# A change to a kernel

A Trainium2 kernel in raw Bass. Each change is traced through the code before it is run; then its result is given, and at the end why.

## The inputs

From the reference program:

~~~python
kernel_name = 'mk_xattn_ffn_d4_seqx_r8_9ecff3'
~~~

The reference program's inputs, by name, type and shape:

~~~text
x: float32 [16, 64, 128]
ctx_1024: float32 [16, 64, 128]
fside_1x16xSxS2_0: float32 [1, 16, 64, 64]
mask_BxS2_if0: int32 [16, 64]
mask_Bx1xSxS2_ik1: int32 [16, 1, 64, 64]
L0_xattn_Wq: float32 [128, 128]
L0_xattn_bq: float32 [128]
L0_xattn_Wk: float32 [128, 128]
L0_xattn_bk: float32 [128]
L0_xattn_Wv: float32 [128, 128]
L0_xattn_bv: float32 [128]
L0_xattn_Wo: float32 [128, 128]
L0_xattn_bo: float32 [128]
L0_ffn_gate_w: float32 [128, 8]
L0_ffn_gate_b: float32 [8]
L0_ffn_rw1: float32 [8, 128, 256]
L0_ffn_rb1: float32 [8, 256]
L0_ffn_rw2: float32 [8, 128, 256]
L0_ffn_rb2: float32 [8, 256]
L0_ffn_rw3: float32 [8, 256, 128]
L0_ffn_rb3: float32 [8, 128]
L0_ffn_sw1: float32 [2, 128, 256]
L0_ffn_sb1: float32 [2, 256]
L0_ffn_sw2: float32 [2, 128, 256]
L0_ffn_sb2: float32 [2, 256]
L0_ffn_sw3: float32 [2, 256, 128]
L0_ffn_sb3: float32 [2, 128]
L1_xattn_wqg: float32 [128]
L1_xattn_bqg: float32 [128]
L1_xattn_wkg: float32 [128]
L1_xattn_bkg: float32 [128]
L1_xattn_wvg: float32 [128]
L1_xattn_bvg: float32 [128]
L1_xattn_wql: float32 [128]
L1_xattn_bql: float32 [128]
L1_xattn_wkl: float32 [128]
L1_xattn_bkl: float32 [128]
L1_xattn_wvl: float32 [128]
L1_xattn_bvl: float32 [128]
L1_xattn_wp: float32 [128]
L1_xattn_bp: float32 [128]
L1_ffn_weight_q: int8 [128, 128]
L1_ffn_weight_scale: float32 [128]
L1_ffn_bias: float32 [128]
L2_xattn_Wk: float32 [128, 128]
L2_xattn_bk: float32 [128]
L2_xattn_Wv: float32 [128, 128]
L2_xattn_bv: float32 [128]
L2_xattn_Wq: float32 [128, 128]
L2_xattn_bq: float32 [128]
L2_xattn_Woff: float32 [80, 128]
L2_xattn_boff: float32 [80]
L2_xattn_Wo: float32 [128, 128]
L2_xattn_bo: float32 [128]
L2_ffn_scores: float32 [512, 8]
L2_ffn_expert_weights: float32 [512, 2]
L2_ffn_expert_indices: int32 [512, 2]
L2_ffn_w1: float32 [8, 128, 512]
L2_ffn_w2: float32 [8, 512, 128]
L2_ffn_bias: float32 [128]
L3_xattn_W_q: float32 [128, 128]
L3_xattn_b_q: float32 [128]
L3_xattn_W_k: float32 [128, 128]
L3_xattn_b_k: float32 [128]
L3_xattn_W_v: float32 [128, 128]
L3_xattn_b_v: float32 [128]
L3_xattn_W_o: float32 [128, 128]
L3_xattn_b_o: float32 [128]
L3_ffn_w_gate: float32 [384, 128]
L3_ffn_w_up: float32 [384, 128]
L3_ffn_w_down: float32 [128, 384]
~~~

## The kernel

This version passes the check below. Parts that the changes do not touch are left out, as marked.

~~~python
from contextlib import ExitStack
import numpy as np
import concourse.bass as bass
from concourse import mybir
P = 128
B, S, D = 16, 64, 128
T = B * S
NT = T // P
H, HD = 16, 8
NK = 5
NE, NSH, TOPK, FH = 8, 2, 2, 256
T2 = 512
# ... lines 13 to 21 left out
ROWS = ["L0_xattn_bv", "L0_xattn_bo", "L1_xattn_wqg", "L1_xattn_wql", "L1_xattn_bqg", "L1_xattn_bql",
# ... lines 23 to 27 left out
NC_EXP = len(COLS)
MATS = ["L0_xattn_Wq", "L0_xattn_Wk", "L0_xattn_Wv", "L0_xattn_Wo",
        "L2_xattn_Wk", "L2_xattn_Wv", "L2_xattn_Wq", "L2_xattn_Wo",
        "L3_xattn_W_q", "L3_xattn_W_k", "L3_xattn_W_v", "L3_xattn_W_o"]
NQ = NE + NSH
C_ID = 0
C_HM = C_ID + P
C_NEGM = C_HM + 4
C_REF = C_NEGM + 1
C_IOTA = C_REF + S
C_ONES = C_IOTA + NE
C_END = C_ONES + 64
# ... lines 40 to 49 left out
    for par in range(2):
        for h2 in range(2):
# ... lines 52 to 63 left out
def over(ap, axis, n):
    wide = ap.unsqueeze(axis)
    shape = list(wide.shape)
    shape[axis] = n
    return wide.broadcast_to(shape)
def build(nc, A, out):
    ctx = ExitStack()
    with ctx:
        def sb(name, shape, dt=F32):
            return ctx.enter_context(nc.sbuf_tensor(name, shape, dt))
        def sem(name):
            return ctx.enter_context(nc.semaphore(name))
        V, G, PE, AC = nc.vector, nc.gpsimd, nc.tensor, nc.scalar
        const = sb("const", [P, C_END])
        rows = sb("rows", [P, len(ROWS), D])
        cols = sb("cols", [P, NC_EXP + 4 * NQ + 2])
        mats = sb("mats", [P, len(MATS), D])
        woff = sb("woff", [P, 2, S])
        x_tm = sb("x_tm", [P, NT, D])
        h_tm = sb("h_tm", [P, NT, D])
        h_fm = sb("h_fm", [P, T])
        ctx_fm = sb("ctx_fm", [P, T])
        ctx_tm = sb("ctx_tm", [P, NT, D])
# ... lines 87 to 91 left out
        arena = sb("arena", [P, 10240])
        weights = sb("weights", [P, 8192])
        ps = ctx.enter_context(nc.psum_tensor("ps", [P, 8, 512], F32))
        def row(name):
            return rows[:, ROWS.index(name), :]
        def col(name):
            i = COLS.index(name)
            return cols[:, i:i + 1]
        def mat(name):
            return mats[:, MATS.index(name), :]
        ident = const[:, C_ID:C_ID + P]
        dve_chain, pool_chain = sem("dve_chain"), sem("pool_chain")
        chained = {"dve": 0, "pool": 0}
        def dve_link(ins):
            chained["dve"] += 1
            ins.then_inc(dve_chain, 1)
            V.wait_ge(dve_chain, chained["dve"])
        def dve_mark(ins):
            chained["dve"] += 1
            ins.then_inc(dve_chain, 1)
            return chained["dve"]
        def pool_link(ins):
            chained["pool"] += 1
            ins.then_inc(pool_chain, 1)
# ... lines 116 to 121 stand in the diff
        b3 = sb("b3", [NQ, D])
        gate_w = sb("gate_w", [P, NE])
        gate_b = sb("gate_b", [P, NE])
        w1 = weights[:, 0:NQ * FH].rearrange("p (e h) -> p e h", e=NQ)
        w2 = weights[:, NQ * FH:2 * NQ * FH].rearrange("p (e h) -> p e h", e=NQ)
        w3 = weights[:, 2 * NQ * FH:3 * NQ * FH].rearrange("p (e k d) -> p e k d", e=NQ, k=2)
        block = ctx.enter_context(nc.Block())
        first_mats = 4
# ... lines 130 to 152 stand in the diff
        def _(pool):
            G.memset(v4[:], 0.0).then_inc(cleared, 1)
        n_sub, n_fm = [0], [0]
# ... lines 156 to 173 stand in the diff
                    ins = V.bn_aggr(mv[:, j, :], stats[:, j, :])
                dve_link(ins)
                V.tensor_scalar(rstd[:], mv[:, :, 1], EPS, None, ALU.add).then_inc(stat_ready, 1)
                dve.wait_ge(std_ready, n + 1)
# ... lines 178 to 180 left out
                for j in range(ON_DVE):
                    ins = V.tensor_scalar(h_tm[:, j, :], x_tm[:, j, :], mv[:, j, 0:1], rstd[:, j:j + 1],
                                          ALU.subtract, ALU.mult)
                    if j == 3:
                        ins.then_inc(h_first, 1)
# ... lines 186 to 191 stand in the diff
                for j in range(ON_DVE, NT):
# ... lines 193 to 198 stand in the diff
                        AC.activation(h_fm[:, 512 * k:512 * k + 512], ps[:, 4 + k, :], ACT.Copy)\
                            .then_inc(hf_ready, 1)
            if feature_major:
                @block.tensor
                def _(pe):
                    if n == 0:
                        pe.wait_ge(const_in, 16)
# ... lines 206 to 218 left out
        def wait_h_tm(eng):
            eng.wait_ge(h_first, n_sub[0])
            eng.wait_ge(h_rest, 2 * n_sub[0])
        def wait_h_fm(eng, half=1):
            eng.wait_ge(hf_ready, 2 * n_fm[0] - 1 + half)
        k_fm = sb("k_fm", [P, T])
        q_fm = sb("q_fm", [P, T])
        o_fm = sb("o_fm", [P, T])
        SCALE = 1.0 / float(np.sqrt(np.float32(HD)))
        kx = kexp[:].rearrange("p (b h k) -> p b h k", b=B, h=4)
        vx = v4[:].rearrange("p (b c m) -> p b c m", b=B, c=8)
        l2buf = sb("l2buf", [P, 8192])
        bqs = sb("bqs", [P, 2])
        bias = arena[:, 8192:9216]
        masks = arena[:, 9216:9728].bitcast(I32).rearrange("p (j k) -> p j k", j=NT)
# ... lines 234 to 240 stand in the diff
            v_ps, v_sb, vx_ready, bq_ok = s("v_ps"), s("v_sb"), s("vx"), s("bq")
            vdup = work[:, 0:2048].rearrange("p (i b e) -> p i b e", i=4, b=4)
            nb = len(banks)
            def guard(t, width, scratch):
# ... lines 245 to 254 left out
            def expand_keys(dve):
                dve.wait_ge(k_sb, 2)
                for k in range(2):
                    src = over(k_fm[:, 512 * k:512 * k + 512].rearrange("p (b k) -> p b k", b=8), 2, 4)
                    hm = over(over(const[:, C_HM:C_HM + 4], 2, S), 1, 8)
                    ins = V.tensor_tensor(kx[:, 8 * k:8 * k + 8], src, hm, ALU.mult)
                ins.then_inc(kx_ready, 1)
            def evacuate(dve, g):
                dve.wait_ge(rows_in, 16)
                dve.wait_ge(v_ps, g + 1)
                V.tensor_tensor(vdup[:, g], ps[:, banks[g % nb], :].rearrange("p (b e) -> p b e", b=4),
                                over(row(bv), 1, 4), ALU.add).then_inc(v_sb, 1)
            def guard_values(dve, half):
                dve.wait_ge(v_sb, 4)
                guard(vdup[:, 2 * half:2 * half + 2].rearrange("p i b e -> p (i b e)"), 1024, work[:, 2048:5120])
                if half == 1:
                    V.sem_inc(v_sb, 1)
            def guard_keys(dve):
                dve.wait_ge(k_sb, 2)
                guard(k_fm[:], T, work[:, 2048:5120])
            def spread_values(act, parts=range(4)):
                act.wait_ge(v_sb, 5 if masked else 4)
                act.wait_ge(cleared, V4_CLEAR_AGAIN if masked else V4_CLEAR)
                for part in parts:
                    h2, par = part // 2, part % 2
                    r = slice(64 * h2, 64 * h2 + 64)
                    c0 = (par * 2 + h2) * HD
                    for g in range(4):
                        src = vdup[r, g].rearrange("p b (c h d) -> p b c h d", c=4, h=4)[:, :, :, par * 2 + h2, :]
                        dst = vx[r, 4 * g:4 * g + 4].rearrange("p b (c t) m -> p b c t m", t=2)[:, :, :, par, c0:c0 + HD]
                        ins = AC.activation(dst, src, ACT.Copy)
                    ins.then_inc(vx_ready, 1)
            @block.tensor
            def _(pe):
                ready(pe)
                if layer == "L0":
                    pe.wait_ge(ctxf_in, 16)
                    pe.wait_ge(mats0_in, 16)
                else:
                    pe.wait_ge(mats_in, 32)
                for k in range(0 if keys else 2):
                    PE.matmul(ps[:, 6 + k, :], mat(wk), ctx_fm[:, 512 * k:512 * k + 512],
                              start=True, stop=True).then_inc(k_ps, 1)
                if not keys:
                    pe.wait_ge(k_sb, 2)
                for g in range(4):
                    if g >= nb:
                        pe.wait_ge(v_sb, g - nb + 1)
                    for b in range(4):
                        for h2 in range(2):
                            ins = PE.matmul(ps[64 * h2:64 * h2 + 64, banks[g % nb], 128 * b:128 * b + 128],
                                            ctx_fm[:, (4 * g + b) * S:(4 * g + b + 1) * S], mat(wv),
                                            start=True, stop=True)
                    ins.then_inc(v_ps, 1)
            @block.scalar
            def _(act):
                ready(act)
                act.wait_ge(cols_in, 16)
                for k in range(0 if keys else 2):
# ... lines 314 to 323 stand in the diff
                dve.wait_ge(const_in, 16)
# ... lines 325 to 385 stand in the diff
                        if g >= 2:
                            pe.wait_ge(sc_ready, 4 * t + g - 1)
                        for b in range(2):
                            ins = PE.matmul(ps[64 * b:64 * b + 64, 2 * (t % 2) + g % 2, 256 * (g // 2):256 * (g // 2) + 256],
                                            q_fm[32 * g:32 * g + 32, t * P + 64 * b:t * P + 64 * b + 64],
                                            kx[32 * g:32 * g + 32, 2 * t + b].rearrange("p h k -> p (h k)"),
                                            start=True, stop=True)
# ... lines 393 to 398 stand in the diff
                        for c in range(4):
                            ins = PE.transpose(ps[:, 4 + k, 128 * c:128 * c + 128],
                                               prob[j % 3][:, (4 * k + c) * 128:(4 * k + c + 1) * 128], ident)
                        ins.then_inc(ptT_ready, 1)
                def weigh_values(j):
                    pe.wait_ge(pt_ready, 2 * j + 2)
                    if j == 0:
                        pe.wait_ge(vx_ready, 4)
# ... lines 407 to 419 left out
                for t in range(NT + 3):
# ... lines 421 to 428 left out
                    if 0 <= t - 3 < NT:
                        j = t - 3
                        pe.wait_ge(of_ready, j + 1)
                        if j >= 1:
                            pe.wait_ge(y_added, j)
# ... lines 434 to 436 left out
            def _(act):
                for t in range(NT + 2):
                    if t < NT:
                        act.wait_ge(sub_ready, t + 1)
                        AC.activation(prob[t % 3], prob[t % 3], ACT.Exp).then_inc(exp_ready, 1)
# ... lines 442 to 449 left out
            if masked:
                @block.gpsimd
                def _(pool):
                    wait_h_tm(pool)
                    pool.wait_ge(rows_in, 16)
                    pool_link(G.tensor_tensor(x_tm[:], x_tm[:], over(row(bo), 1, NT), ALU.add))
                    for j in range(NT):
                        pool.wait_ge(mx_ready, j + 1)
                        pr3 = prob[j % 3].rearrange("p (h k) -> p h k", h=H)
                        G.tensor_tensor(pr3, pr3, over(mx[:, j % 2], 2, S), ALU.subtract).then_inc(sub_ready, 1)
            @block.vector
            def _(dve):
                if masked:
                    dve.wait_ge(bm_ready, NT)
                for t in range(NT + 5):
                    if t < NT:
                        pr = prob[t % 3].rearrange("p (g h k) -> p g h k", g=4, h=4)
# ... lines 467 to 498 left out
                    if 0 <= t - 3 < NT:
                        j = t - 3
                        dve.wait_ge(o_ready, j + 1)
                        if masked:
                            dve_link(V.tensor_scalar(rb, ps[:, 6, 128:256], 1.0, None, ALU.max))
                            V.reciprocal(rb, rb).then_inc(rb_ready, 1)
                        else:
                            V.reciprocal(rb, ps[:, 6, 128:256]).then_inc(rb_ready, 1)
                        dve.wait_ge(rb_ready, j + 1)
# ... lines 508 to 513 stand in the diff
                        dve.wait_ge(y_added, t - 4)
# ... lines 515 to 522 stand in the diff
            lg_ps, gates_ok, gT_ps, gT_ok = s("logits"), s("gates"), s("gatesT"), s("gatesT_sb")
            shifted, powered = s("less_max"), s("exp")
            by_ps = s("bias_ps")
            up_ps, silu_ok, glu_ok, y_ps, y_added = s("up_ps"), s("silu"), s("glu"), s("y_ps"), s("y_added")
            lin_ps = s("lin_ps")
            lg = arena[:, 0:64].rearrange("p (j e) -> p j e", j=NT)
            pr = arena[:, 64:128].rearrange("p (j e) -> p j e", j=NT)
            t1 = arena[:, 128:192].rearrange("p (j e) -> p j e", j=NT)
            t2 = arena[:, 192:256].rearrange("p (j e) -> p j e", j=NT)
            first = arena[:, 256:320].rearrange("p (j e) -> p j e", j=NT)
            m8 = arena[:, 320:328]
            back = arena[:, 328:336]
            gates = arena[:, 336:336 + NT * NQ].rearrange("p (j e) -> p j e", j=NT)
# ... lines 536 to 578 stand in the diff
                dve_link(V.tensor_tensor(first, first, pr, ALU.mult))
                V.tensor_tensor(gates[:, :, 0:NE], lg, first, ALU.add).then_inc(gates_ok, 1)
            @block.tensor
# ... lines 582 to 587 stand in the diff
                            pe.wait_ge(silu_ok, 2 * (u - 1) + k + 1)
                        PE.matmul(ps[:, k, :], w1[:, e, P * k:P * k + P], h_fm[:, t], start=True, stop=True)\
                            .then_inc(up_ps, 1)
                    for k in range(2):
                        if u >= 1:
                            pe.wait_ge(glu_ok, 2 * (u - 1) + k + 1)
                        PE.matmul(ps[:, 2 + k, :], w2[:, e, P * k:P * k + P], h_fm[:, t], start=True, stop=True)\
                            .then_inc(lin_ps, 1)
                def down(u):
                    e, half = units[u]
                    pe.wait_ge(glu_ok, 2 * u + 2)
                    if u >= 2:
                        pe.wait_ge(y_added, u - 1)
                    for t in range(4):
                        for k in range(2):
# ... lines 603 to 614 stand in the diff
                                ins = PE.transpose(ps[0:NQ, 6 + k, P * j:P * j + P], gates[:, 4 * k + j, :], ident)
                            ins.then_inc(gT_ps, 1)
                        pe.wait_ge(gT_ok, 2)
                        for k in range(2):
                            for j in range(4):
                                ins = PE.matmul(ps[:, 6 + k, P * j:P * j + P],
# ... lines 621 to 624 left out
            def _(act):
                for u, (e, half) in enumerate(units):
                    for k in range(2):
                        act.wait_ge(up_ps, 2 * u + k + 1)
                        if u >= 1:
# ... lines 630 to 643 stand in the diff
                    for t in range(4):
                        j = 4 * half + t
                        ins = V.scalar_tensor_tensor(out=x_tm[:, j], in0=ps[:, 4 + u % 2, P * t:P * t + P],
                                                     scalar=gates[:, j, e:e + 1], in1=x_tm[:, j],
                                                     op0=ALU.mult, op1=ALU.add)
                    ins.then_inc(y_added, 1)
                for u, (e, half) in enumerate(units):
                    for k in range(2):
                        dve.wait_ge(lin_ps, 2 * u + k + 1)
                        dve.wait_ge(silu_ok, 2 * u + k + 1)
                        if u >= 2:
# ... lines 655 to 668 stand in the diff
                all_stats(range(4))
                accumulate(len(units) - 1)
                dve.wait_ge(y_added, len(units))
                all_stats(range(4, NT))
                V.sem_inc(x_done, 1)
        wn = sb("wn", [P, 9, P])
        wT = sb("wT", [P, 9, P])
        halves_done = sem("halves_done")
        ffn3_in, scales_ok, wq_ok, wT_ps, wT_ok = (sem("ffn3_in"), sem("scales"), sem("ffn3_w"), sem("ffn3_wT_ps"),
                                                    sem("ffn3_wT"))
        blocks = wn[:].rearrange("p c (g i) -> p (c g) i", i=32)
        wsc, winv = sb("wsc", [P, 36]), sb("winv", [P, 36])
        @block.sync
        def _(sp):
            for i, name in enumerate(("w_gate", "w_up")):
                sp.dma_start(wn[:, 3 * i:3 * i + 3, :], A[name].rearrange("(c p) i -> p c i", p=P)).then_inc(ffn3_in, 16)
            sp.dma_start(wn[:, 6:9, :], A["w_down"].rearrange("p (c i) -> p c i", c=3)).then_inc(ffn3_in, 16)
# ... lines 686 to 695 left out
        def _(pool):
            pool.wait_ge(scales_ok, 1)
            pool_link(G.tensor_tensor(blocks, blocks, over(winv[:], 2, 32), ALU.mult))
            pool_link(G.tensor_scalar(blocks, blocks, MAGIC, -MAGIC, ALU.add, ALU.add))
            G.tensor_tensor(blocks, blocks, over(wsc[:], 2, 32), ALU.mult).then_inc(wq_ok, 1)
# ... lines 701 to 703 left out
        mask_in, picks_in, picks_ok = sem("mask_in"), sem("picks_in"), sem("picks_ok")
        kv_ps, kv_ok = sem("def_kv_ps"), sem("def_kv")
        kv = kexp[:].rearrange("p (j h v b d) -> p j h v b d", j=NT, h=H, v=2, b=2)
        @block.sync
        def _(sp):
            sp.dma_start(l2buf[:, 0:26 * P], A["picks"]).then_inc(picks_in, 16)
            for b in range(2):
                sp.dma_start(mask_sb[S * b:S * b + S],
                             A["mask"].rearrange("(j b) s -> b j s", b=2)[b].partition_broadcast(S)).then_inc(mask_in, 16)
# ... lines 713 to 715 left out
        kg_ok, vg_ok = sem("chan_k"), sem("chan_v")
        @block.gpsimd
        def _(pool):
            pool.wait_ge(picks_in, 16)
            G.tensor_copy(picks_b[:].rearrange("p a b -> p (a b)"), l2buf[:, 0:26 * P]).then_inc(picks_ok, 1)
            pool.wait_ge(x_done, 1)
            G.memset(kexp[:], 0.0).then_inc(cleared, 1)
            pool.wait_ge(picks_ok, 1)
            G.memset(l2buf[:, 0:4096], 0.0).then_inc(cleared, 1)
            pool.wait_ge(ctxt_in, 16)
            pool.wait_ge(rows_in, 16)
# ... lines 727 to 733 left out
        def _(act):
            act.wait_ge(cols_in, 16)
            act.wait_ge(ctxf_in, 16)
            for i, name in enumerate(("g", "l")):
                AC.activation(va[:, i], ctx_fm[:], ACT.Identity, bias=col(f"L1_xattn_bv{name}"),
                              scale=col(f"L1_xattn_wv{name}")).then_inc(vg_ok, 1)
# ... lines 740 to 756 left out
        def keys_values_l2_blocks(act, banks):
            act.wait_ge(cleared, KV_CLEAR)
            for bank in banks:
                act.wait_ge(kv_ps, bank + 1)
                for b in range(2):
                    r = slice(S * b, S * b + S)
                    for v in range(2):
                        src = ps[r, 6 + bank % 2, :].rearrange("p (j v h d) -> p j v h d", j=2, v=2, h=H)[:, :, v]
                        ins = AC.activation(kv[r, 2 * bank:2 * bank + 2, :, v, b, :], src, ACT.Copy)
                    ins.then_inc(kv_ok, 1)
        def channel_attention(n):
            s = lambda name: sem(f"chan_{name}")
            q_ok, s_ps, sub_ok, e_ok, ab_ok, y_ps = (
# ... lines 770 to 778 left out
            def _(dve):
                wait_h_tm(dve)
                for i, name in enumerate(("g", "l")):
                    dve_link(V.tensor_tensor(qa[:, i], h_tm[:], over(row(f"L1_xattn_wq{name}"), 1, NT), ALU.mult))
                    V.tensor_tensor(qa[:, i], qa[:, i], over(row(f"L1_xattn_bq{name}"), 1, NT), ALU.add)\
                        .then_inc(q_ok, 1)
                dve_link(V.tensor_tensor(x_tm[:], x_tm[:], over(row("L1_xattn_bp"), 1, NT), ALU.add))
            @block.tensor
            def _(pe):
# ... lines 788 to 795 left out
                for i in range(sets):
                    pe.wait_ge(kg_ok, 2 * i + 2)
                    pe.wait_ge(q_ok, i + 1)
# ... lines 799 to 848 left out
            def _(act):
                for k, (bank, c0, c1) in enumerate(weight_banks):
                    act.wait_ge(wT_ps, k + 1)
                    AC.activation(wT[:, c0:c1, :].rearrange("p c k -> p (c k)"), ps[:, bank, 0:P * (c1 - c0)], ACT.Copy)\
                        .then_inc(wT_ok, 1)
                for i in range(sets):
                    act.wait_ge(sub_ok, i + 1)
                    AC.activation(at[:, B * i:B * i + B], at[:, B * i:B * i + B], ACT.Exp,
                                  scale=float(D) ** -0.5).then_inc(e_ok, 1)
                keys_values_l2_blocks(act, (0, 1))
# ... lines 859 to 875 left out
            def _(sp):
                sp.dma_start(wq8[:], A["wq8"]).then_inc(wq8_in, 16)
# ... lines 878 to 919 left out
            def _(act):
                keys_values_l2_blocks(act, (2, 3))
                act.wait_ge(xT_ps, 1)
                AC.activation(xT, ps[:, 0, :].bitcast(BF16), ACT.Copy).then_inc(xT_ok, 1)
        int8_linear(3)
        def deformable(n):
            s = lambda name: sem(f"def_{name}")
            q_ps, q_sb, qt_ps, qt_ok, qx_ok = s("q_ps"), s("q_sb"), s("qt_ps"), s("qt"), s("qx")
# ... lines 928 to 946 left out
            t1 = [l2buf[:, 6144:6656], spare[:, 512:1024]]
# ... lines 948 to 951 left out
            units = [(hg, half) for hg in range(4) for half in range(2)]
# ... lines 953 to 989 left out
            def _(act):
                for k in range(2):
                    act.wait_ge(q_ps, k + 1)
                    AC.activation(q_fm[:, 512 * k:512 * k + 512], ps[:, 6 + k, :], ACT.Identity,
                                  bias=col("L2_xattn_bq")).then_inc(q_sb, 1)
                for g in range(2):
                    act.wait_ge(off_ps, g + 1)
                    AC.activation(off[g], ps[:, 2 + g, :], ACT.Identity,
                                  bias=cols[:, NC_EXP + 4 * NQ + g:NC_EXP + 4 * NQ + g + 1]).then_inc(off_sb, 1)
                    if g == 0:
                        for k in range(2):
                            act.wait_ge(l3_keys[0], k + 1)
                            AC.activation(k_fm[:, 512 * k:512 * k + 512], ps[:, k, :], ACT.Identity,
                                          bias=col("L3_xattn_b_k")).then_inc(l3_keys[1], 1)
# ... lines 1004 to 1027 left out
            def _(pool):
                positions(pool, G, pool_link, 0, slice(4, 8), parts1_ok)
                positions(pool, G, pool_link, 1, slice(0, 8), parts1_ok)
            @block.vector
            def _(dve):
                positions(dve, V, dve_link, 0, slice(0, 4), parts_ok)
                dve.wait_ge(qt_ps, 1)
                for c in range(4):
                    src = ps[:, c // 2, 256 * (c % 2):256 * (c % 2) + 256].rearrange("p (b h d) -> p h b d", b=2, h=H)
                    bias = over(row("L2_xattn_bq").rearrange("p (h d) -> p h d", h=H), 2, 2)
                    ins = V.tensor_tensor(qt[:, c], src, bias, ALU.add)
                ins.then_inc(qt_ok, 1)
                wait_h_tm(dve)
                dve_link(V.tensor_tensor(x_tm[:], x_tm[:], over(row("L2_xattn_bo"), 1, NT), ALU.add))
# ... lines 1042 to 1252 left out
        def _(pe):
            pe.wait_ge(picks_ok, 1)
        deformable(4)
        moe2_in = sem("moe2_in")
        bias_in, bm_ready, bm_done = sem("bias_in"), sem("bias_seen"), sem("bias_ready")
# ... lines 1258 to 1328 left out
            def _(act):
                for e in range(NE):
                    if e >= 2:
                        act.wait_ge(y_ps, e - 1)
                    for k in range(4):
                        act.wait_ge(up_ps, 4 * e + k + 1)
                        AC.activation(hid[:, e % 2, k, :], ps[:, k, :], ACT.Gelu).then_inc(g_ok, 1)
                    beside_gelu(act, e)
        @block.sync
        def _(sp):
            sp.wait_ge(x_done, 2)
            sp.dma_start(m2w1, A["moe2_w1"]).then_inc(moe2_in, 16)
            sp.dma_start(m2w2, A["moe2_w2"]).then_inc(moe2_in, 16)
            sp.dma_start(idx[:], A["moe2_idx"]).then_inc(moe2_in, 16)
            sp.dma_start(gw[:], A["moe2_gw"]).then_inc(moe2_in, 16)
        @block.gpsimd
        def _(pool):
            pool.wait_ge(x_done, 5)
            G.memset(v4[:], 0.0).then_inc(cleared, 1)
        @block.sync
        def _(sp):
            sp.wait_ge(x_done, 5)
            sp.dma_start(masks, A["attn_mask"].rearrange("(j p) k -> p j k", p=P)).then_inc(bias_in, 16)
            for b in range(2):
                sp.dma_start(bias[S * b:S * b + S].rearrange("p (h k) -> p h k", h=H),
                             A["attn_bias"].rearrange("h q k -> q h k")).then_inc(bias_in, 16)
        def free_after_5(eng):
            eng.wait_ge(x_done, 5)
        l3, (evacuate, guard_keys, expand_keys, guard_values, spread_values, l3_v_sb) = keys_values(
            6, "L3", "L3_xattn_W_k", "L3_xattn_W_v", "L3_xattn_b_q", "L3_xattn_b_k", "L3_xattn_b_v",
            True, l2buf[:, 0:5120], (6, 7, 3, 2), free_after_5, keys=l3_keys)
# ... lines 1360 to 1387 left out
        def _(pool):
            pen = arena[:, 7680:8192].rearrange("p (j k) -> p j k", j=NT)
            for i, j in enumerate(seen_order):
                pool.wait_ge(bm_ready, i + 1)
                G.tensor_tensor(seen_bias[:, j], seen_bias[:, j], over(pen[:, j], 1, H), ALU.add)\
                    .then_inc(bm_done, 1)
# ... lines 1394 to 1460 left out
                def evacuate(i):
                    for m in range(6 * i, 6 * i + 6):
                        act.wait_ge(mm_ps, m + 1)
                        AC.activation((gate, up)[i][:, 512 * (m % 6):512 * (m % 6) + 512], ps[:, m % 4, :], ACT.Copy)\
                            .then_inc(mm_sb, 1)
# ... lines 1466 to 1560 left out
        def _(sp):
            for k in range(2):
                sp.wait_ge(halves_done, k + 1)
                sp.dma_start(out.rearrange("(j p) d -> p j d", p=P)[:, 4 * k:4 * k + 4], x_tm[:, 4 * k:4 * k + 4])\
                    .then_inc(out_done, 16)
            sp.wait_ge(out_done, 32)
# ... lines 1567 to 1583 left out
    cols = np.concatenate(
        [np.stack([a[n] for n in COLS], 1)]
        + [biases[i].reshape(NQ, 2, P).transpose(2, 0, 1).reshape(P, 2 * NQ) for i in (1, 2)]
        + [boff.reshape(P, 2)], 1)
# ... lines 1588 to 1609 left out
    arrays, A = {}, {}
# ... lines 1611 to 1613 left out
        A[name] = nc.dram_tensor(f"in_{name}", v.shape, mybir.dt.from_np(v.dtype), kind="ExternalInput").ap()
# ... lines 1615 to 1618 left out
~~~

## The check

Each version is built for the chip and then run in the instruction-level simulator with its race detector on. The run must end, and the outputs must be finite and agree with the reference within bounds. A version can fail by a data race, a semaphore race, a deadlock, NaN or inf, wrong values, a read of memory that it has not written, or a refusal by the build. The simulator fills memory that was never written with NaN and refuses most reads of bytes that still belong to an earlier tile.

## Change 1, to the kernel above

~~~diff
--- before.py
+++ after.py
@@ -116,6 +116,7 @@
             G.wait_ge(pool_chain, chained["pool"])
         x_in, const_in, ctxf_in, ctxt_in = sem("x_in"), sem("const_in"), sem("ctxf_in"), sem("ctxt_in")
         rows_in, cols_in, mats_in = sem("rows_in"), sem("cols_in"), sem("mats_in")
+        rows0_in = sem("rows0_in")
         moe0_in = sem("moe0_in")
         x_done = sem("x_done")
         hf_ready = sem("hf_ready")
@@ -130,23 +131,28 @@
         mats0_in = sem("mats0_in")
         @block.sync
         def _(sp):
-            sp.dma_start(mats[:, 0:first_mats], A["mats"][:, 0:first_mats]).then_inc(mats0_in, 16)
-            sp.dma_start(x_tm[:], A["x"].rearrange("(j p) d -> p j d", p=P)).then_inc(x_in, 16)
+            x_rows = A["x"].rearrange("(j p) d -> p j d", p=P)
+            for k in range(2):
+                sp.dma_start(x_tm[:, 4 * k:4 * k + 4], x_rows[:, 4 * k:4 * k + 4]).then_inc(x_in, 16)
             sp.dma_start(const[:], A["const"]).then_inc(const_in, 16)
+            sp.dma_start(cols[:], A["cols"]).then_inc(cols_in, 16)
+            sp.dma_start(rows[:, 0:2], A["rows"][0:2].partition_broadcast(P)).then_inc(rows0_in, 16)
+            sp.wait_ge(ctxf_in, 16)
+            sp.wait_ge(const_in, 16)
             sp.dma_start(w1, A["moe0_w1"]).then_inc(moe0_in, 16)
             sp.dma_start(w2, A["moe0_w2"]).then_inc(moe0_in, 16)
             sp.dma_start(w3, A["moe0_w3"]).then_inc(moe0_in, 16)
             sp.dma_start(b3[:], A["moe0_b3"]).then_inc(moe0_in, 16)
             sp.dma_start(gate_w[:], A["gate_w"]).then_inc(moe0_in, 16)
             sp.dma_start(gate_b[:], A["gate_b"].partition_broadcast(P)).then_inc(moe0_in, 16)
+            sp.dma_start(rows[:, 2:], A["rows"][2:].partition_broadcast(P)).then_inc(rows_in, 16)
+            sp.dma_start(ctx_tm[:], A["ctx"].rearrange("(j p) d -> p j d", p=P)).then_inc(ctxt_in, 16)
             sp.dma_start(mats[:, first_mats:], A["mats"][:, first_mats:]).then_inc(mats_in, 16)
             sp.dma_start(woff[:], A["woff"]).then_inc(mats_in, 16)
         @block.scalar
         def _(act):
+            act.dma_start(mats[:, 0:first_mats], A["mats"][:, 0:first_mats]).then_inc(mats0_in, 16)
             act.dma_start(ctx_fm[:], A["ctx_fm"]).then_inc(ctxf_in, 16)
-            act.dma_start(cols[:], A["cols"]).then_inc(cols_in, 16)
-            act.dma_start(rows[:], A["rows"].partition_broadcast(P)).then_inc(rows_in, 16)
-            act.dma_start(ctx_tm[:], A["ctx"].rearrange("(j p) d -> p j d", p=P)).then_inc(ctxt_in, 16)
         cleared = sem("cleared")
         V4_CLEAR, KV_CLEAR, AB_CLEAR, V4_CLEAR_AGAIN = 1, 2, 3, 4
         @block.gpsimd
@@ -156,18 +162,20 @@
         stat_ready, std_ready, tr_ready = sem("var"), sem("std"), sem("hT")
         shift_ready, h_first, h_rest = sem("shift"), sem("h_first"), sem("h_rest")
         shift = sb("shift", [P, NT])
+        table = sb("table", [P, 1])
         ON_DVE = 5
         def tile_stats(j):
             return V.bn_stats(stats[:, j, :], x_tm[:, j, :])
-        def layernorm(feature_major=True):
+        def layernorm(feature_major=True, between=None):
             n = n_sub[0]
             n_sub[0] += 1
             nf = n_fm[0]
             @block.vector
             def _(dve):
                 if n == 0:
-                    dve.wait_ge(x_in, 16)
                     for j in range(NT):
+                        if j % 4 == 0:
+                            dve.wait_ge(x_in, 4 * j + 16)
                         ins = tile_stats(j)
                     dve_link(ins)
                 for j in range(NT):
@@ -186,6 +194,9 @@
                 ins.then_inc(h_rest, 1)
             @block.scalar
             def _(act):
+                if n == 0:
+                    act.wait_ge(cols_in, 16)
+                AC.activation(table[:], cols[:, 0:1], ACT.Sqrt)
                 act.wait_ge(stat_ready, n + 1)
                 AC.activation(rstd[:], rstd[:], ACT.Sqrt).then_inc(std_ready, 1)
                 act.wait_ge(shift_ready, n + 1)
@@ -193,6 +204,8 @@
                     ins = AC.activation(h_tm[:, j, :], x_tm[:, j, :], ACT.Identity, bias=shift[:, j:j + 1],
                                         scale=rstd[:, j:j + 1])
                 ins.then_inc(h_rest, 1)
+                if between is not None:
+                    between(act)
                 if feature_major:
                     for k in range(2):
                         act.wait_ge(tr_ready, 2 * nf + k + 1)
@@ -234,7 +247,7 @@
         seen = arena[:, 9728:10240].rearrange("p (j k) -> p j k", j=NT)
         seen_scale = arena[:, 7168:7680].rearrange("p (j k) -> p j k", j=NT)
         seen_bias = l2buf[:].rearrange("p (j h k) -> p j h k", j=NT, h=H)
-        def keys_values(n, layer, wk, wv, bq, bk, bv, masked, work, banks, ready, before_dve=None, keys=None):
+        def keys_values(n, layer, wk, wv, bq, bk, bv, masked, work, banks, ready, keys=None):
             s = lambda name: sem(f"{layer}_{name}")
             k_ps, k_sb = keys or (s("k_ps"), s("k_sb"))
             kx_ready = s("kx")
@@ -314,10 +327,6 @@
                     act.wait_ge(k_ps, k + 1)
                     AC.activation(k_fm[:, 512 * k:512 * k + 512], ps[:, 6 + k, :], ACT.Identity,
                                   bias=col(bk)).then_inc(k_sb, 1)
-            if before_dve is not None:
-                before_dve()
-            if not masked:
-                block.scalar(spread_values)
             @block.vector
             def _(dve):
                 ready(dve)
@@ -325,61 +334,64 @@
                 dve.wait_ge(cols_in, 16)
                 V.tensor_scalar(bqs[:, int(masked):int(masked) + 1], col(bq), 1.0 if masked else SCALE, None,
                                 ALU.mult).then_inc(bq_ok, 1)
-                if not masked:
-                    expand_keys(dve)
-                    for g in range(4):
-                        evacuate(dve, g)
+            return (kx_ready, vx_ready, bq_ok, guard), (evacuate, guard_keys, expand_keys, guard_values, spread_values, v_sb)
+        def attention(n, layer, wq, wo, bo, prepared, masked, bm_ready=None):
             if masked:
-                return (kx_ready, vx_ready, bq_ok, guard), (evacuate, guard_keys, expand_keys, guard_values, spread_values, v_sb)
-            return kx_ready, vx_ready, bq_ok, guard
-        def attention(n, layer, wq, wo, bo, prepared, masked, bm_ready=None):
-            kx_ready, vx_ready, bq_ok, guard = prepared
+                kx_ready, vx_ready, bq_ok, guard = prepared
+            else:
+                kx_ready, vx_ready, bq_ok, v_sb = prepared
             s = lambda name: sem(f"{layer}_{name}")
+            bo_added = s("bo_added")
             prob = [arena[:, 1024 * i:1024 * i + 1024] for i in range(3)]
             pT = [arena[:, 3072 + 1024 * i:4096 + 1024 * i] for i in range(2)]
             mx = arena[:, 6144:6144 + 32].rearrange("p (i h) -> p i h", i=2)
             rb = arena[:, 6208:6208 + 128]
             ones = const[:, C_ONES:C_ONES + 64].rearrange("p (t m) -> p t m", t=2)
-            q_ps, q_sb = s("q_ps"), s("q_sb")
+            q_ps, q_sb = (s("q_ps"), s("q_sb")) if masked else (l0_q_ps, l0_q_sb)
             q_ok, mx_ready, clean = (s("q_ok"), s("max"), s("clean")) if masked else (None, None, None)
             sc_ready, sc_read, sub_ready, exp_ready = s("scores"), s("scores_read"), s("less_max"), s("exp")
             ptT_ready, pt_ready = s("probsT"), s("probsT_sb")
             o_ready, rb_ready = s("o_ps"), s("sums")
             of_ready, y_ready, y_added = s("o_fm"), s("y"), s("y_added")
-            @block.tensor
-            def _(pe):
-                if layer == "L3":
+            if masked:
+                @block.tensor
+                def _(pe):
                     pe.wait_ge(x_done, n)
-                for k in range(2):
-                    wait_h_fm(pe, k if masked else 1)
-                    PE.matmul(ps[:, 6 + k, :], mat(wq), h_fm[:, 512 * k:512 * k + 512],
-                              start=True, stop=True).then_inc(q_ps, 1)
-            @block.scalar
-            def _(act):
-                act.wait_ge(bq_ok, 1)
-                for k in range(2):
-                    act.wait_ge(q_ps, k + 1)
-                    AC.activation(q_fm[:, 512 * k:512 * k + 512], ps[:, 6 + k, :], ACT.Identity,
-                                  bias=bqs[:, int(masked):int(masked) + 1], scale=1.0 if masked else SCALE)\
-                        .then_inc(q_sb, 1)
-            @block.vector
-            def _(dve):
-                if masked:
+                    for k in range(2):
+                        wait_h_fm(pe, k)
+                        PE.matmul(ps[:, 6 + k, :], mat(wq), h_fm[:, 512 * k:512 * k + 512],
+                                  start=True, stop=True).then_inc(q_ps, 1)
+                @block.scalar
+                def _(act):
+                    act.wait_ge(bq_ok, 1)
+                    for k in range(2):
+                        act.wait_ge(q_ps, k + 1)
+                        AC.activation(q_fm[:, 512 * k:512 * k + 512], ps[:, 6 + k, :], ACT.Identity,
+                                      bias=bqs[:, 1:2]).then_inc(q_sb, 1)
+                @block.vector
+                def _(dve):
                     for k in range(2):
                         dve.wait_ge(q_sb, k + 1)
                         guard(q_fm[:, 512 * k:512 * k + 512], 512, arena[:, 0:3072])
                         V.sem_inc(q_ok, 1)
-                else:
-                    wait_h_tm(dve)
-                    dve.wait_ge(rows_in, 16)
-                    dve_link(V.tensor_tensor(x_tm[:], x_tm[:], over(row(bo), 1, NT), ALU.add))
+            else:
+                @block.gpsimd
+                def _(pool):
+                    wait_h_tm(pool)
+                    pool.wait_ge(rows0_in, 16)
+                    pool.wait_ge(v_sb, 4)
+                    G.tensor_tensor(x_tm[:], x_tm[:], over(row(bo), 1, NT), ALU.add).then_inc(bo_added, 1)
             @block.tensor
             def _(pe):
-                pe.wait_ge(q_ok if masked else q_sb, 1 if masked else 2)
+                pe.wait_ge(q_ok if masked else q_sb, 1)
                 pe.wait_ge(kx_ready, 1)
                 def scores(t):
-                    if masked and t == NT // 2:
-                        pe.wait_ge(q_ok, 2)
+                    if t == NT // 2:
+                        pe.wait_ge(q_ok if masked else q_sb, 2)
+                    if t == NT // 2 and not masked:
+                        pe.wait_ge(kx_ready, 2)
+                    if t == 1 and not masked:
+                        pe.wait_ge(v_sb, 2)
                     for g in range(4):
                         if t >= 2 and g < 2:
                             pe.wait_ge(sc_read, 2 * (t - 2) + g + 1)
@@ -393,6 +405,8 @@
                         ins.then_inc(sc_ready, 1)
                 def transposes(j):
                     pe.wait_ge(clean if masked else exp_ready, j + 1)
+                    if j == 0 and not masked:
+                        pe.wait_ge(v_sb, 4)
                     for k in range(2):
                         if j >= 1:
                             pe.wait_ge(pt_ready, 2 * (j - 1) + k + 1)
@@ -508,6 +522,8 @@
                         V.tensor_tensor(o_fm[:, j * P:j * P + P], ps[:, 6, 0:128], rb, ALU.mult).then_inc(of_ready, 1)
                     if 0 <= t - 4 < NT:
                         j = t - 4
+                        if j == 0 and not masked:
+                            dve.wait_ge(bo_added, 1)
                         dve.wait_ge(y_ready, j + 1)
                         V.tensor_tensor(x_tm[:, j], x_tm[:, j], ps[:, 7, 0:128], ALU.add).then_inc(y_added, 1)
                     if 0 <= t - 5 < NT:
@@ -515,8 +531,81 @@
                         ins = tile_stats(t - 5)
                 dve_link(ins)
                 V.sem_inc(x_done, 1)
-        l0 = keys_values(0, "L0", "L0_xattn_Wk", "L0_xattn_Wv", "L0_xattn_bq", "L0_xattn_bk", "L0_xattn_bv",
-                         False, arena[:, 0:5120], (0, 1, 2, 3), lambda eng: None, layernorm)
+        def first_keys_values():
+            s = lambda name: sem(f"L0_{name}")
+            k_ps, k_sb, kx_ready = s("k_ps"), s("k_sb"), s("kx")
+            v_ps, v_sb, vx_ready, bq_ok = s("v_ps"), s("v_sb"), s("vx"), s("bq")
+            vdup = arena[:, 0:2048].rearrange("p (i b e) -> p i b e", i=4, b=4)
+            v_banks = (2, 3, 4, 5)
+            @block.tensor
+            def _(pe):
+                pe.wait_ge(mats0_in, 16)
+                pe.wait_ge(ctxf_in, 16)
+                for k in range(2):
+                    PE.matmul(ps[:, 6 + k, :], mat("L0_xattn_Wk"), ctx_fm[:, 512 * k:512 * k + 512],
+                              start=True, stop=True).then_inc(k_ps, 1)
+            def keep_keys(act):
+                for k in range(2):
+                    act.wait_ge(k_ps, k + 1)
+                    AC.activation(k_fm[:, 512 * k:512 * k + 512], ps[:, 6 + k, :], ACT.Identity,
+                                  bias=col("L0_xattn_bk")).then_inc(k_sb, 1)
+            layernorm(between=keep_keys)
+            @block.tensor
+            def _(pe):
+                def values(g):
+                    for b in range(4):
+                        for h2 in range(2):
+                            ins = PE.matmul(ps[64 * h2:64 * h2 + 64, v_banks[g], 128 * b:128 * b + 128],
+                                            ctx_fm[:, (4 * g + b) * S:(4 * g + b + 1) * S], mat("L0_xattn_Wv"),
+                                            start=True, stop=True)
+                    ins.then_inc(v_ps, 1)
+                values(0)
+                values(1)
+                pe.wait_ge(k_sb, 2)
+                for k in range(2):
+                    wait_h_fm(pe, k)
+                    PE.matmul(ps[:, 6 + k, :], mat("L0_xattn_Wq"), h_fm[:, 512 * k:512 * k + 512],
+                              start=True, stop=True).then_inc(l0_q_ps, 1)
+                values(2)
+                values(3)
+            @block.scalar
+            def _(act):
+                act.wait_ge(bq_ok, 1)
+                for k in range(2):
+                    act.wait_ge(l0_q_ps, k + 1)
+                    AC.activation(q_fm[:, 512 * k:512 * k + 512], ps[:, 6 + k, :], ACT.Identity,
+                                  bias=bqs[:, 0:1], scale=SCALE).then_inc(l0_q_sb, 1)
+                AC.activation(table[:], cols[:, 0:1], ACT.Exp)
+                act.wait_ge(cleared, V4_CLEAR)
+                for part in range(4):
+                    h2, par = part // 2, part % 2
+                    r = slice(64 * h2, 64 * h2 + 64)
+                    c0 = (par * 2 + h2) * HD
+                    for g in range(4):
+                        act.wait_ge(v_sb, g + 1)
+                        src = vdup[r, g].rearrange("p b (c h d) -> p b c h d", c=4, h=4)[:, :, :, par * 2 + h2, :]
+                        dst = vx[r, 4 * g:4 * g + 4].rearrange("p b (c t) m -> p b c t m", t=2)[:, :, :, par, c0:c0 + HD]
+                        ins = AC.activation(dst, src, ACT.Copy)
+                    ins.then_inc(vx_ready, 1)
+            @block.vector
+            def _(dve):
+                dve.wait_ge(const_in, 16)
+                dve.wait_ge(cols_in, 16)
+                V.tensor_scalar(bqs[:, 0:1], col("L0_xattn_bq"), SCALE, None, ALU.mult).then_inc(bq_ok, 1)
+                for k in range(2):
+                    dve.wait_ge(k_sb, k + 1)
+                    src = k_fm[:, 512 * k:512 * k + 512].rearrange("p (b k) -> p b k", b=8)
+                    for h in range(4):
+                        ins = V.tensor_scalar(kx[:, 8 * k:8 * k + 8, h], src, const[:, C_HM + h:C_HM + h + 1], None, ALU.mult)
+                    ins.then_inc(kx_ready, 1)
+                dve.wait_ge(rows0_in, 16)
+                for g in range(4):
+                    dve.wait_ge(v_ps, g + 1)
+                    V.tensor_tensor(vdup[:, g], ps[:, v_banks[g], :].rearrange("p (b e) -> p b e", b=4),
+                                    over(row("L0_xattn_bv"), 1, 4), ALU.add).then_inc(v_sb, 1)
+            return kx_ready, vx_ready, bq_ok, v_sb
+        l0_q_ps, l0_q_sb = sem("L0_q_ps"), sem("L0_q_sb")
+        l0 = first_keys_values()
         attention(0, "L0", "L0_xattn_Wq", "L0_xattn_Wo", "L0_xattn_bo", l0, False)
         def moe0(n):
             s = lambda name: sem(f"moe0_{name}")
@@ -536,43 +625,30 @@
             gT = arena[0:NQ, 512:512 + T]
             silu = arena[:, 2048:2048 + 1024].rearrange("p (k t) -> p k t", k=2)
             glu = arena[:, 4096:4096 + 2048].rearrange("p (i k t) -> p i k t", i=2, k=2)
-            units = [(e, half) for e in range(NQ) for half in range(2)]
+            units = [(e, half) for e in (*range(NE, NQ), *range(NE)) for half in range(2)]
+            SHARED = 2 * NSH
             def bias_col(which, e, k):
                 i = NC_EXP + which * 2 * NQ + 2 * e + k
                 return cols[:, i:i + 1]
-            @block.tensor
-            def _(pe):
-                pe.wait_ge(moe0_in, 96)
-                wait_h_fm(pe)
-                for j in range(NT):
-                    ins = PE.matmul(ps[:, 6, NE * j:NE * j + NE], h_fm[:, j * P:j * P + P], gate_w[:],
-                                    start=True, stop=True)
-                ins.then_inc(lg_ps, 1)
-            @block.scalar
-            def _(act):
-                act.wait_ge(shifted, 1)
-                AC.activation(pr, t1, ACT.Exp).then_inc(powered, 1)
             def pick_first(src, dst):
                 dve_link(V.tensor_reduce(m8, src, AX.X, ALU.max))
                 dve_link(V.tensor_tensor(t2, src, over(m8, 2, NE), ALU.is_equal))
                 dve_link(V.tensor_tensor(t2, t2, over(back, 1, NT), ALU.mult))
                 dve_link(V.tensor_reduce(m8, t2, AX.X, ALU.max))
                 dve_link(V.tensor_tensor(dst, t2, over(m8, 2, NE), ALU.is_equal))
-            @block.vector
-            def _(dve):
-                V.tensor_scalar(back, const[:, C_IOTA:C_IOTA + NE], -1.0, float(NE), ALU.mult, ALU.add)
-                V.memset(gates, 1.0 / NSH)
-                dve.wait_ge(moe0_in, 96)
+            def logits(dve):
                 dve.wait_ge(lg_ps, 1)
                 dve_link(V.tensor_tensor(lg, ps[:, 6, 0:64].rearrange("p (j e) -> p j e", j=NT),
                                          over(gate_b[:], 1, NT), ALU.add))
                 dve_link(V.tensor_reduce(m8, lg, AX.X, ALU.max))
                 V.tensor_tensor(t1, lg, over(m8, 2, NE), ALU.subtract).then_inc(shifted, 1)
+            def probabilities(dve):
                 dve.wait_ge(powered, 1)
                 dve_link(V.tensor_reduce(m8, pr, AX.X, ALU.add))
                 dve_link(V.reciprocal(m8, m8))
                 dve_link(V.tensor_tensor(pr, pr, over(m8, 2, NE), ALU.mult))
                 pick_first(pr, first)
+            def second(dve):
                 dve_link(V.scalar_tensor_tensor(out=t1, in0=first, scalar=-2.0, in1=pr, op0=ALU.mult, op1=ALU.add))
                 dve_link(V.tensor_tensor(lg, first, pr, ALU.mult))
                 pick_first(t1, first)
@@ -582,6 +658,8 @@
             def _(pe):
                 def up(u):
                     e, half = units[u]
+                    if u < 2:
+                        wait_h_fm(pe, u)
                     t = slice(512 * half, 512 * half + 512)
                     for k in range(2):
                         if u >= 1:
@@ -603,12 +681,17 @@
                             ins = PE.matmul(ps[:, 4 + u % 2, P * t:P * t + P], glu[:, u % 2, k, P * t:P * t + P],
                                             w3[:, e, k, :], start=(k == 0), stop=(k == 1))
                     ins.then_inc(y_ps, 1)
+                pe.wait_ge(moe0_in, 96)
                 up(0)
                 up(1)
+                for j in range(NT):
+                    ins = PE.matmul(ps[:, 6, NE * j:NE * j + NE], h_fm[:, j * P:j * P + P], gate_w[:],
+                                    start=True, stop=True)
+                ins.then_inc(lg_ps, 1)
                 for u in range(len(units)):
                     if u >= 1 and u + 1 < len(units):
                         up(u + 1)
-                    if u == 1:
+                    if u == SHARED:
                         pe.wait_ge(gates_ok, 1)
                         for k in range(2):
                             for j in range(4):
@@ -630,14 +713,21 @@
                             act.wait_ge(glu_ok, 2 * (u - 1) + k + 1)
                         AC.activation(silu[:, k, :], ps[:, k, :], ACT.Silu, bias=bias_col(0, e, k)).then_inc(silu_ok, 1)
                     if u == 1:
+                        act.wait_ge(shifted, 1)
+                        AC.activation(pr, t1, ACT.Exp).then_inc(powered, 1)
+                    if u == SHARED + 1:
                         for k in range(2):
                             act.wait_ge(gT_ps, k + 1)
                             AC.activation(gT[:, 512 * k:512 * k + 512], ps[0:NQ, 6 + k, :], ACT.Copy).then_inc(gT_ok, 1)
             @block.vector
             def _(dve):
-                dve.wait_ge(gates_ok, 1)
+                V.tensor_scalar(back, const[:, C_IOTA:C_IOTA + NE], -1.0, float(NE), ALU.mult, ALU.add)
+                dve_link(V.memset(gates, 1.0 / NSH))
+                dve.wait_ge(moe0_in, 96)
                 def accumulate(u):
                     e, half = units[u]
+                    if u == SHARED:
+                        dve.wait_ge(gates_ok, 1)
                     dve.wait_ge(y_ps, u + 1)
                     if u >= 2:
                         dve.wait_ge(y_added, u - 1)
@@ -655,14 +745,20 @@
                             dve.wait_ge(y_ps, u - 1)
                         V.scalar_tensor_tensor(out=glu[:, u % 2, k, :], in0=ps[:, 2 + k, :], scalar=bias_col(1, e, k),
                                                in1=silu[:, k, :], op0=ALU.add, op1=ALU.mult).then_inc(glu_ok, 1)
+                    if u == 1:
+                        logits(dve)
                     if u == 2:
+                        probabilities(dve)
+                    if u == 3:
+                        second(dve)
+                    if u == SHARED + 1:
                         for k in range(2):
                             dve.wait_ge(by_ps, k + 1)
                             dve_link(V.tensor_tensor(x_tm[:, 4 * k:4 * k + 4], x_tm[:, 4 * k:4 * k + 4],
                                                      ps[:, 6 + k, :].rearrange("p (j d) -> p j d", j=4), ALU.add))
                     if u >= 2:
                         accumulate(u - 2)
-                    if u == 4:
+                    if u == 8:
                         input_scales(dve)
                 accumulate(len(units) - 2)
                 dve.wait_ge(y_added, len(units) - 1)
~~~

### Trace

1. The diff, in order.
- `rows0_in` is added.
- Sync loads x as two halves onto `x_in`, then const, cols and rows 0:2 (`rows0_in`). It waits on ctx and const before the moe0 weights, rows 2: and ctx_tm.
- Scalar loads `mats0` and `ctx_fm` only.
- `table` [P,1] is added. The layernorm waits on `x_in` at j = 0 and 4, gets a Sqrt warm-up and a `between` hook.
- `keys_values` loses its unmasked branches and `before_dve`.
- `attention` splits by `masked`: for L0 the `bo` add moves to Pool (`bo_added`), and PE gets finer waits on `q_sb`, `kx_ready` and `v_sb`.
- `first_keys_values` is new: vdup in arena 0:2048, banks 2 to 5 for values, 6 and 7 for keys and queries, and ACT order keys, queries, spread.
- moe0 visits the shared experts first, and routing is interleaved with units 1 to 3.

2. x load. The writers are `sp.dma_start(x_tm[:, 4 * k:4 * k + 4], ...).then_inc(x_in, 16)` for k = 0 and 1, with no wait between. The reader is `if j % 4 == 0: dve.wait_ge(x_in, 4 * j + 16)`: 16 at j=0, 32 at j=4. Both DMAs are 128-partition transfers and can be in flight together. Can the 16 be met by increments other than the first DMA's? The Trainium skill's DMA page says each of a DMA's engines posts its own +1, completion is not FIFO per issuing engine, and two in-flight DMAs sharing a semaphore let a wait pass before the first has fully landed. For example, 15 increments from half 0 and one from half 1 make 16. `tile_stats(0)` then reads x_tm[:, 0] with one engine's share possibly missing. No line closes this. The 32 at j=4 is the full total and is sound, but tiles 0 to 3 have already been read.

3. Other shared DMA semaphores. `moe0_in` is raised by six DMAs and waited at 96, the total. `mats_in` has two and is waited at 32. `rows0_in` and `rows_in` have one each. These hold.

4. Rows split. `ROWS` begins with L0 bv and bo, so rows 0:2 cover both. vdup evacuation and the Pool add wait for `rows0_in` 16. The printed later users wait for `rows_in`, directly or after the Pool and DVE waits. No fault is found in the printed lines.

5. Warm-up. `cols[:, 0:1]` is read after `cols_in` 16 at n=0. `table` is written only by ACT and never read. The operands are SBUF fp32, so they are legal.

6. PSUM banks in L0. Keys go to 6 and 7; queries reuse them after `k_sb` 2. The layernorm transposes use 4 and 5. values(0) and values(1) use 2 and 3. values(2) and values(3) use 4 and 5, after `wait_h_fm(pe, 0)` and `(pe, 1)`, that is `hf_ready` 1 and 2, so both evacuations are over. Scores t=0 use banks 0 and 1; t=1 uses 2 and 3 behind `pe.wait_ge(v_sb, 2)`; transposes use 4 and 5 behind `v_sb` 4. Bank 6 takes the outputs only after `vx_ready` 4, which ACT posts after both query reads; ScalarE is strict FIFO. Banks are in order.

7. kx. DVE posts `kx_ready` 1 for batches 0 to 7 and 2 for 8 to 15. Scores for t=0..3 use batches 0 to 7, and t=4 waits for 2. `q_sb` 1 covers columns 0:512, which is t=0..3. Consistent.

8. Arena reuse. vdup is `arena[:, 0:2048]`, exactly `prob[0]` and `prob[1]`. The removed order ran `spread_values` on ACT before the query activations, so `q_sb` implied that spread reads were issued first, and scores waited for `q_sb` 2. Now ACT posts `l0_q_sb` first and reads vdup afterwards, four parts of four groups. PE starts scores(0) on `q_sb` 1 and `kx_ready` 1. May DVE then write prob[0] while ACT still reads vdup? In the printed lines only PE waits for `vx_ready`, in `weigh_values`. The DVE body that fills `prob[t % 3]` is left out, so a wait there cannot be excluded. On the printed lines nothing orders DVE's write at t=0 with ACT's parts 0 to 3. This is a second suspicion, a data race, later in the run.

9. `bo` on Pool. It reads x_tm after `wait_h_tm`, when h_tm has been fully derived. DVE's next x_tm write, at t=4, waits for `bo_added` 1. Pool's wait on `v_sb` 4 is reached without Pool's help. No cycle.

10. moe0 order. units 0..3 are the shared experts (8 and 9), and u=4 is the first routed one. up(0) and up(1) wait for `hf_ready` by half, matching t. The logits go into bank 6 after up(1). ACT at u=1 posts silu, then waits for `shifted`. DVE at u=1 makes glu, waits for `lg_ps`, then posts `shifted`. PE needs only glu and silu of unit 0 for up(1), so no cycle appears. DVE finishes `second` at u=3 and posts `gates_ok`; PE waits at u=4 and DVE reads by_ps at u=5. PE's up(5) precedes the transposes in that trip, so glu for u=5 can be made. accumulate(2) and accumulate(3) read shared columns set by the memset.

11. gates. The memset is linked before accumulate(0), and the routed write touches columns 0:NE while shared accumulates use NE and up. `accumulate(SHARED)` is reached at u=6, after `gates_ok`. Values agree; only the summation order changes.

12. Weighing. Two faults stand on the printed lines. The `x_in` wait for 16 can be met by a mix of two DMAs' increments, on the very first DVE wait, whatever the hidden lines hold. The vdup/prob overlap comes later and depends partly on unseen DVE lines. The forecast is that the run is stopped for a semaphore race at `x_in`, with the arena data race as the next candidate.

Verdict before the run: it fails with a semaphore race (chance of passing: 17 in 100).

### Result

The version failed with a semaphore race.

~~~text
SemaphoreRace: DVE (I-85) waits for semaphore $102 x_in >= 16, which can be met by SP (I-52) (incremented it to 16) and also by SP (I-53) (incremented it to 32): on hardware the wait may pass after either.
~~~

## Trying a fix

Step 2 found it: DVE (I-85) waits for `x_in` 16, which SP I-52 (to 16) or I-53 (to 32) can meet. Each half needs its own semaphore. Step 8's vdup overlap, an unwaited `rows_in`, and an unwaited `y_added` before the bias add are closed too.

~~~diff
--- before.py
+++ after.py
@@ -118,4 +118,5 @@
         rows_in, cols_in, mats_in = sem("rows_in"), sem("cols_in"), sem("mats_in")
         rows0_in = sem("rows0_in")
+        x1_in = sem("x1_in")
         moe0_in = sem("moe0_in")
         x_done = sem("x_done")
@@ -134,5 +135,5 @@
             x_rows = A["x"].rearrange("(j p) d -> p j d", p=P)
             for k in range(2):
-                sp.dma_start(x_tm[:, 4 * k:4 * k + 4], x_rows[:, 4 * k:4 * k + 4]).then_inc(x_in, 16)
+                sp.dma_start(x_tm[:, 4 * k:4 * k + 4], x_rows[:, 4 * k:4 * k + 4]).then_inc((x_in, x1_in)[k], 16)
             sp.dma_start(const[:], A["const"]).then_inc(const_in, 16)
             sp.dma_start(cols[:], A["cols"]).then_inc(cols_in, 16)
@@ -176,5 +177,5 @@
                     for j in range(NT):
                         if j % 4 == 0:
-                            dve.wait_ge(x_in, 4 * j + 16)
+                            dve.wait_ge((x_in, x1_in)[j // 4], 16)
                         ins = tile_stats(j)
                     dve_link(ins)
@@ -342,5 +343,5 @@
                 kx_ready, vx_ready, bq_ok, v_sb = prepared
             s = lambda name: sem(f"{layer}_{name}")
-            bo_added = s("bo_added")
+            bo_added = None if masked else s("bo_added")
             prob = [arena[:, 1024 * i:1024 * i + 1024] for i in range(3)]
             pT = [arena[:, 3072 + 1024 * i:4096 + 1024 * i] for i in range(2)]
@@ -476,4 +477,6 @@
                 if masked:
                     dve.wait_ge(bm_ready, NT)
+                else:
+                    dve.wait_ge(vx_ready, 4)
                 for t in range(NT + 5):
                     if t < NT:
@@ -753,4 +756,5 @@
                         second(dve)
                     if u == SHARED + 1:
+                        dve.wait_ge(y_added, u - 2)
                         for k in range(2):
                             dve.wait_ge(by_ps, k + 1)
@@ -875,4 +879,5 @@
             def _(dve):
                 wait_h_tm(dve)
+                dve.wait_ge(rows_in, 16)
                 for i, name in enumerate(("g", "l")):
                     dve_link(V.tensor_tensor(qa[:, i], h_tm[:], over(row(f"L1_xattn_wq{name}"), 1, NT), ALU.mult))
~~~

Each half of x now raises one semaphore, so either 16 names one DMA. `vx_ready` 4 ends ACT's vdup reads before `prob` is filled; `rows_in` covers L1's rows on DVE; `y_added` 3 precedes the bias add at u = 5. None of these producers waits for the new waits, so no cycle appears. L3 no longer takes `bo_added`, which offsets `x1_in`. Left-out lines may still hide a second race. Chance of passing: 76 in 100.

The patched version stopped with an error in the simulator.

~~~text
AssertionError: Valid range for Sqrt on the Scalar Engine is [0.0, 3.32306998946229e35], got -0.500418
~~~

### A second try, on top of the first

The `x_in` message is gone, so the first cause held; a second fault, hidden behind it, now shows. The simulator refuses a Sqrt on the Scalar Engine whose input is -0.500418, below the valid range's 0.0. Change 1 added `AC.activation(table[:], cols[:, 0:1], ACT.Sqrt)` as a warm-up. `cols` is stacked from the arrays named in `COLS`, and nothing keeps them from being negative. The other printed Sqrt takes `rstd`, a variance plus `EPS`, so the warm-up is very likely the source. Its result is never used, but its input must still lie in the domain. The first column of the identity, 0 or 1 in each partition, does. It lies in `const`, so ACT must wait for `const_in`. The `cols_in` wait stays for `keep_keys`. The Exp warm-up accepts negative inputs and stays.

~~~diff
--- before.py
+++ after.py
@@ -198,5 +198,6 @@
                 if n == 0:
                     act.wait_ge(cols_in, 16)
-                AC.activation(table[:], cols[:, 0:1], ACT.Sqrt)
+                    act.wait_ge(const_in, 16)
+                AC.activation(table[:], const[:, C_ID:C_ID + 1], ACT.Sqrt)
                 act.wait_ge(stat_ready, n + 1)
                 AC.activation(rstd[:], rstd[:], ACT.Sqrt).then_inc(std_ready, 1)
~~~

The warm-up now takes the square root of 0 or 1, inside the stated range. `const_in` has one DMA and reaches 16 before Sync waits for anything that ACT computes, so the wait cannot block. Later layernorms run after the same wait in ACT's order. The earlier stop came at the very first activation on this path, so most of the kernel has not yet run, and a later race or overlap may still appear. Chance of passing: 77 in 100.

The patched version passed the check.

The run confirms that the patched version passes, though it was not run on a chip. The split of `x_in` cures the race. The Sqrt hunk gives a result that nothing reads an input inside the simulator's range. It changes no value that the kernel uses, so this hunk only quiets the simulator's check. The waits on `vx_ready`, `rows_in` and `y_added`, stated flatly in the first try, rest partly on left-out lines, and no run tested them alone. The `vx_ready` wait gives up any overlap of the spread with the vector loop's start.

## Why change 1 failed

On a semaphore that several DMAs in flight together raise, a wait proves that one of them has landed only if that DMA's full count is needed to reach it. The message shows it, and the Trainium skill's DMA page says why: each of a DMA's engines finishes on its own. Before the change one DMA of 16 filled `x_tm`, so 16 was the total. A chip would be exposed too: the page reports stale partitions observed on trn2 in this pattern. This kernel on a chip was not run.

The runs showed a second fault. A table warm-up is still a real activation, and the simulator checks its input against the function's range even when nothing reads the result. The kernel before the change had no such warm-up. Among the printed lines its only Sqrt took a variance plus `EPS`.

The trace in hindsight. The forecast was right. Step 2 decided it, and step 3 rightly separated the semaphores that are waited at their totals.

Step 5 missed the second fault: it judged the warm-up by memory and dtype alone and did not ask which values `cols[:, 0:1]` may hold.

Step 8's suspicion rests partly on left-out vector-engine lines. The runs do not settle it, since the patched version makes the vector engine wait for `vx_ready` 4 before it can fill `prob`. Step 4 says that the printed later users of rows wait for `rows_in`, directly or behind others. The vector block of `channel_attention` shows no such wait in its printed lines, and whether left-out lines ordered it is not known.

Steps 10 and 11 did not ask whether the writes of `accumulate(2)` to `x_tm` are complete before the bias add at u = 5 reads them. No printed line of change 1 waits for `y_added` 3 there; the first try adds that wait, and the runs do not show whether the check would have stopped without it.

To carry over. When a change splits one load into several DMAs that stay in flight together, check every wait on their shared semaphore: a wait below the full total does not show that the first piece has landed, even on one issuing queue. For an added warm-up activation, check also that its input values lie in the function's range.
